# Placement of the PE warm-up matmuls in the recurrent layer's step loop

A Trainium2 kernel in raw Bass, reviewed for correctness before it was run.

## The reference

~~~python
import numpy as np
import jax
import jax.numpy as jnp
def _softmax(x, axis=-1):
    return jax.nn.softmax(x, axis=axis)
def _gelu(x):
    return jax.nn.gelu(x, approximate=True)
def _silu(x):
    return jax.nn.silu(x)
def _sigmoid(x):
    return jax.nn.sigmoid(x)
def _layernorm(x, axis=-1, eps=1e-05):
    m = jnp.mean(x, axis=axis, keepdims=True)
    v = jnp.var(x, axis=axis, keepdims=True)
    return (x - m) / jnp.sqrt(v + eps)
def _scatter_add(tgt, idx, src, axis=0):
    return tgt.at[idx].add(src)
def _segment_sum(src, seg, n):
    return jax.ops.segment_sum(src, seg, n)
kernel_name = 'mk_cond_resid_d2_seqx_r4_c0d4d3'
def setup_inputs(seed: int=0):
    np.random.seed(seed)
    _w = jnp.asarray
    def _rec_inputs():
        import jax
        import jax.numpy as jnp
        _rk = jax.random.key(seed)
        x = -0.0003929 + 0.9999 * jax.random.normal(jax.random.fold_in(_rk, 1), (64, 64, 256), jnp.float32)
        _lenS = 64 - jax.random.randint(jax.random.fold_in(_rk, 7), (64,), 0, max(1, 64 // 4) + 1, jnp.int32)
        _lenS2 = 64 - jax.random.randint(jax.random.fold_in(_rk, 8), (64,), 0, max(1, 64 // 4) + 1, jnp.int32)
        cond_1024 = 0.00782532 + 1.00527 * jax.random.normal(jax.random.fold_in(_rk, 11), (64, 256), jnp.float32)
        return (x, cond_1024)
    x, cond_1024 = _rec_inputs()
    def _L0_cond_setup():
        import jax, jax.numpy as jnp
        import numpy as np
        EPS = 1e-08
        key = jax.random.key(seed)
        ks = jax.random.split(key, 8)
        B, S, D, H = (8, 512, 256, 256)
        scale = 1.0 / np.sqrt(D)
        return {'input_seq': jax.random.normal(ks[0], (B, S, D), dtype=jnp.float32), 'initial_hidden': jax.random.normal(ks[1], (B, H), dtype=jnp.float32), 'W_f': jax.random.normal(ks[2], (H, D), dtype=jnp.float32) * scale, 'b_f': jnp.zeros((H,), dtype=jnp.float32), 'W_i': jax.random.normal(ks[3], (H, D), dtype=jnp.float32) * scale, 'b_i': jnp.zeros((H,), dtype=jnp.float32), 'W_h': jax.random.normal(ks[4], (H, D), dtype=jnp.float32) * scale, 'b_h': jnp.zeros((H,), dtype=jnp.float32)}
    _L0_cond_all = _L0_cond_setup()
    _L0_cond_in = {k: v for k, v in _L0_cond_all.items() if k in ('W_f', 'b_f', 'W_i', 'b_i', 'W_h', 'b_h')}
    del _L0_cond_all
    def _L1_cond_setup():
        import jax, jax.numpy as jnp
        import numpy as np
        N, T, D, H = (128, 128, 256, 256)
        key = jax.random.key(seed)
        k1, k2, k3, k4 = jax.random.split(key, 4)
        x = jax.random.normal(k1, (N, T, D), dtype=jnp.float32)
        h0 = jax.random.normal(k2, (N, H), dtype=jnp.float32)
        Wx = jax.random.normal(k3, (D, H), dtype=jnp.float32) / np.sqrt(D)
        Wh = jax.random.normal(k4, (H, H), dtype=jnp.float32) / np.sqrt(H)
        b = jnp.zeros((H,), dtype=jnp.float32)
        return {'x': x, 'h0': h0, 'Wx': Wx, 'Wh': Wh, 'b': b}
    _L1_cond_all = _L1_cond_setup()
    _L1_cond_in = {k: v for k, v in _L1_cond_all.items() if k in ('Wx', 'Wh', 'b')}
    del _L1_cond_all
    return {'x': x, 'cond_1024': cond_1024, 'L0_cond_W_f': _L0_cond_in['W_f'], 'L0_cond_b_f': _L0_cond_in['b_f'], 'L0_cond_W_i': _L0_cond_in['W_i'], 'L0_cond_b_i': _L0_cond_in['b_i'], 'L0_cond_W_h': _L0_cond_in['W_h'], 'L0_cond_b_h': _L0_cond_in['b_h'], 'L1_cond_Wx': _L1_cond_in['Wx'], 'L1_cond_Wh': _L1_cond_in['Wh'], 'L1_cond_b': _L1_cond_in['b']}
def reference(x, cond_1024, L0_cond_W_f, L0_cond_b_f, L0_cond_W_i, L0_cond_b_i, L0_cond_W_h, L0_cond_b_h, L1_cond_Wx, L1_cond_Wh, L1_cond_b):
    import jax
    import jax.numpy as jnp
    def _L0_cond_ref(input_seq, initial_hidden, W_f, b_f, W_i, b_i, W_h, b_h):
        import jax, jax.numpy as jnp
        import numpy as np
        EPS = 1e-08
        forget_gate = jax.nn.sigmoid(jnp.einsum('bsd,hd->bsh', input_seq, W_f) + b_f)
        input_gate = jax.nn.sigmoid(jnp.einsum('bsd,hd->bsh', input_seq, W_i) + b_i)
        gate_sum = forget_gate + input_gate + EPS
        forget_norm = forget_gate / gate_sum
        input_norm = input_gate / gate_sum
        candidate = jnp.einsum('bsd,hd->bsh', input_seq, W_h) + b_h
        new_info = input_norm * candidate
        log_ret = jnp.log(forget_norm + EPS)
        log_cumprod = jnp.cumsum(log_ret, axis=1)
        B, _, H = log_cumprod.shape
        padded = jnp.concatenate([jnp.zeros((B, 1, H), dtype=log_cumprod.dtype), log_cumprod], axis=1)
        scaling = jnp.exp(log_cumprod[:, -1:, :] - padded[:, :-1, :])
        hidden = jnp.cumsum(scaling * new_info, axis=1)
        hidden = hidden + jnp.exp(log_cumprod) * initial_hidden[:, None, :]
        return hidden
    def _L1_cond_ref(x, h0, Wx, Wh, b):
        import jax, jax.numpy as jnp
        import numpy as np
        N, T, D, H = (128, 128, 256, 256)
        xp = jnp.einsum('ntd,dh->nth', x, Wx) + b
        def step(prev_h, xp_t):
            next_h = jnp.tanh(xp_t + prev_h @ Wh)
            return (next_h, next_h)
        _, h = jax.lax.scan(step, h0, jnp.swapaxes(xp, 0, 1))
        return jnp.swapaxes(h, 0, 1)
    x = x + _L0_cond_ref(x, cond_1024, L0_cond_W_f, L0_cond_b_f, L0_cond_W_i, L0_cond_b_i, L0_cond_W_h, L0_cond_b_h)
    x = x + _L1_cond_ref(x, cond_1024, L1_cond_Wx, L1_cond_Wh, L1_cond_b)
    return x
_drawn_inputs = setup_inputs
def setup_inputs(seed=0):
    import zlib
    import numpy as np
    out = dict(_drawn_inputs(seed))
    spreads = {'L0_cond_b_f': (0.0, 0.8),
     'L0_cond_b_i': (0.0, 0.8),
     'L0_cond_b_h': (0.0, 0.8),
     'L1_cond_b': (0.0, 0.1)}
    factors = {}
    for name, (base, spread) in spreads.items():
        noise = np.random.default_rng([zlib.crc32(name.encode()), seed]).standard_normal(out[name].shape)
        drawn = base * np.exp(spread * noise) if base else spread * noise
        out[name] = jnp.asarray(drawn.astype(out[name].dtype))
    for name, factor in factors.items():
        out[name] = (out[name] * factor).astype(out[name].dtype)
    return out
~~~

## The kernel before

This version passed the check below.

~~~python
from contextlib import ExitStack
import concourse.bass as bass
from concourse import mybir
F32 = mybir.dt.float32
F32R = mybir.dt.float32r
BF16 = mybir.dt.bfloat16
ALU = mybir.AluOpType
ACT = mybir.ActivationFunctionType
P = 128
B = 64
S = 64
D = 256
HALVES = D // P
T = 8
NCH = S // T
COLS = T * B
RING = 4
SUF = 3
EPS = 1e-8
WARM_UP = 9
def build(nc, x, cond, w_f, b_f, w_i, b_i, w_h, b_h, wx, wh, b_x, out):
    with ExitStack() as ctx:
        def sb(name, shape, dt=F32):
            return ctx.enter_context(nc.sbuf_tensor(name, shape, dt))
        def sem(name):
            return ctx.enter_context(nc.semaphore(name))
        x_rows = sb("x_rows", [P, 2, T // 2 * D])
        o_rows = x_rows
        d_first = x_rows[:, 0, :].rearrange("p (a c) -> p a c", a=2)
        x_hi = sb("x_hi", [P, NCH, HALVES, COLS], F32R)
        x_lo = sb("x_lo", [P, NCH, HALVES, COLS], F32R)
        r_d = sb("r_d", [P, NCH + 1, HALVES, COLS])
        q_s = sb("q_s", [P, NCH, HALVES, COLS])
        den = sb("den", [P, RING, HALVES, COLS])
        suf = sb("suf", [P, SUF, HALVES, COLS])
        h_t = sb("h_t", [P, 2, HALVES, COLS])
        w_rows = h_t[:, :, :, :].rearrange("p n a c -> p (n a c)")[:, 0:3 * HALVES * D]\
            .rearrange("p (g a d) -> p g a d", g=3, a=HALVES)
        wt_hi = sb("wt_hi", [P, 3, HALVES, D], F32R)
        wt_lo = sb("wt_lo", [P, 3, HALVES, D], F32R)
        wx_f = sb("wx_f", [P, HALVES, D])
        wx_hi = sb("wx_hi", [P, HALVES, D], F32R)
        wx_lo = sb("wx_lo", [P, HALVES, D], F32R)
        wh_f = sb("wh_f", [P, HALVES, D])
        cond_rows = sb("cond_rows", [B, D])
        bias = sb("bias", [P, 3, HALVES])
        bx_rows = sb("bx_rows", [3, D])
        bx_rest = sb("bx_rest", [3, D])
        bx_part = sb("bx_part", [3, D], BF16)
        bx_part2 = sb("bx_part2", [3, D], BF16)
        bx_3 = sb("bx_3", [3, D], BF16)
        ones = sb("ones", [3, COLS], BF16)
        ident = sb("ident", [P, P])
        eps_col = sb("eps_col", [P, 1])
        first = sb("first", [P, 1])
        ps = ctx.enter_context(nc.psum_tensor("ps", [P, 8, COLS], F32))
        XT, CAND = 4, 6
        WT, H0T, WARM = (0, 6, 7), 3, 2
        x_landed = [sem(f"x_landed{q}") for q in range(2)]
        w_landed = [sem(f"w_landed{g}") for g in range(3)]
        cond_landed = sem("cond_landed")
        wx_landed = sem("wx_landed")
        wh_landed = sem("wh_landed")
        bias_landed = sem("bias_landed")
        bx_landed = sem("bx_landed")
        zeroed = sem("zeroed")
        ident_ready = sem("ident_ready")
        wt_in_psum = sem("wt_in_psum")
        wt_hi_ready = sem("wt_hi_ready")
        wt_lo_ready = sem("wt_lo_ready")
        h0_ready = sem("h0_ready")
        bx_step = sem("bx_step")
        bx_ready = sem("bx_ready")
        xt_in_psum = sem("xt_in_psum")
        x_hi_ready = sem("x_hi_ready")
        x_lo_ready = sem("x_lo_ready")
        gate_in_psum = sem("gate_in_psum")
        gate_ready = sem("gate_ready")
        den_ready = sem("den_ready")
        ln_ready = sem("ln_ready")
        inv_ready = sem("inv_ready")
        u_ready = sem("u_ready")
        u_first_ready = sem("u_first_ready")
        r_ready = sem("r_ready")
        r_last_ready = sem("r_last_ready")
        ones_ready = sem("ones_ready")
        suf_steps = sem("suf_steps")
        i_inv_ready = sem("i_inv_ready")
        i_inv_second_ready = sem("i_inv_second_ready")
        q_ready = sem("q_ready")
        q_last_ready = sem("q_last_ready")
        cand_in_psum = sem("cand_in_psum")
        w_ready = [sem(f"w_ready{a}") for a in range(HALVES)]
        w_first_ready = sem("w_first_ready")
        w_second_ready = sem("w_second_ready")
        cand_moved = sem("cand_moved")
        w_moved_ready = sem("w_moved_ready")
        s_steps = sem("s_steps")
        d_steps = sem("d_steps")
        x_sum_ready = sem("x_sum_ready")
        xd_ready = sem("xd_ready")
        x1_ready = sem("x1_ready")
        x1_hi_ready = sem("x1_hi_ready")
        x1_lo_ready = sem("x1_lo_ready")
        z_in_psum = sem("z_in_psum")
        h_ready = sem("h_ready")
        o_ready = sem("o_ready")
        o_in_psum = sem("o_in_psum")
        o_rows_ready = sem("o_rows_ready")
        o_last_ready = sem("o_last_ready")
        o_last_in_psum = sem("o_last_in_psum")
        o_last_rows_ready = sem("o_last_rows_ready")
        o_stored = [sem(f"o_stored{q}") for q in range(2)]
        def chunk_rows(tensor, c):
            return tensor[:, c * T:(c + 1) * T, :].rearrange("b (j k) d -> j b (k d)", j=2)
        def cols(t, n=1):
            return slice(t * B, (t + n) * B)
        def half_cols(th):
            return cols(th * T // 2, T // 2)
        def d_of(c):
            return d_first if c == 0 else r_d[:, c + 1]
        def last_out_psum(k):
            at = k % 2 * D if k < 2 else 0
            return ps[:, 4 * (NCH % 2) + (2, 2, 3, 0)[k], at:at + D]
        def chunk_of(n):
            return NCH - 1 - n
        CAND_ORDER = [7, 6, 5, 0, 4, 3, 1, 2]
        CAND_BANK = [CAND, CAND, CAND, XT, 0, 2, CAND, 0]
        EARLY_AFTER = {2: 0, 4: 1, 6: 2}
        EARLY = len(EARLY_AFTER)
        def split_after(c):
            if c == 0:
                return {1: (0, 1), 5: (1, 0), 6: (1, 1)}
            if c == 1:
                return {4: (2, 0), 5: (2, 1)}
            if c == 2:
                return {0: (3, 0), 1: (3, 1), 6: (4, 0), 7: (4, 1)}
            return {5: (c + 2, 0), 6: (c + 2, 1)} if c + 2 < NCH else {}
        OUT_STEPS = [(), (5, 6), (2, 3), (4, 5)]
        TRANSPOSES = [[0] * 16,
                      [0] * 9 + [2] * 4 + [0] * 3,
                      [0] * 3 + [2] * 4 + [0] * 9,
                      [0] * 7 + [2] * 4 + [0] * 5]
        PIECES = [[0] * 16,
                  [0] * 13 + [9, 6, 9],
                  [0] * 7 + [3] * 6 + [2] * 3,
                  [0] + [2] * 6 + [0] * 4 + [3, 2, 3, 2, 2]]
        MOVED = {4: x_rows[:, 1, :].rearrange("p (a c) -> p a c", a=2), 3: h_t[:, 1], 2: den[:, RING - 1]}
        MOVED_ORDER = [4, 3, 2]
        USED_ORDER = [3, 2, 4]
        block = ctx.enter_context(nc.Block())
        @block.sync
        def _(sp):
            def load_x(n):
                for j in range(2):
                    sp.dma_start(x_rows[j * B:(j + 1) * B, n % 2, :], chunk_rows(x, chunk_of(n))[j])\
                        .then_inc(x_landed[n % 2], 16)
            load_x(0)
            for g, w in enumerate((w_f, w_i)):
                sp.dma_start(w_rows[:, g, :, :], w.rearrange("(a p) d -> p a d", p=P)).then_inc(w_landed[g], 16)
            load_x(1)
            sp.dma_start(w_rows[:, 2, :, :], w_h.rearrange("(a p) d -> p a d", p=P)).then_inc(w_landed[2], 16)
            sp.dma_start(cond_rows[:, :], cond).then_inc(cond_landed, 16)
            sp.dma_start(wx_f[:, :, :], wx.rearrange("(a p) d -> p a d", p=P)).then_inc(wx_landed, 16)
            sp.dma_start(wh_f[:, :, :], wh.rearrange("(a p) d -> p a d", p=P)).then_inc(wh_landed, 16)
            for n in range(2, NCH):
                sp.wait_ge(xt_in_psum, n - 1)
                load_x(n)
            for c in range(NCH - 1):
                sp.wait_ge(o_rows_ready, 2 * c + 2)
                for j in range(2):
                    sp.dma_start(chunk_rows(out, c)[j], o_rows[j * B:(j + 1) * B, c % 2, :])\
                        .then_inc(o_stored[c % 2], 16)
            sp.wait_ge(o_rows_ready, 2 * NCH - 1)
            for k, part in ((1, slice(0, 3 * D)), (2, slice(3 * D, 4 * D))):
                sp.wait_ge(o_last_rows_ready, k)
                for j in range(2):
                    sp.dma_start(chunk_rows(out, NCH - 1)[j][:, part],
                                 o_rows[j * B:(j + 1) * B, (NCH - 1) % 2, part]).then_inc(o_stored[1], 16)
            sp.wait_ge(o_stored[0], 32 * (NCH // 2))
            sp.wait_ge(o_stored[1], 32 * (NCH // 2 + 1))
        @block.gpsimd
        def _(pool):
            nc.gpsimd.memset(ident[:, :], 0.0).then_inc(zeroed, 1)
            pool.wait_ge(zeroed, 1)
            nc.gpsimd.affine_select(out=ident[:, :], in_=ident[:, :], compare_op=ALU.not_equal, fill=1.0,
                                    base=0, pattern=[[-1, P]], channel_multiplier=1).then_inc(ident_ready, 1)
            def i_by_den(n):
                pool.wait_ge(inv_ready, n + 1)
                nc.gpsimd.tensor_tensor(q_s[:, chunk_of(n)], q_s[:, chunk_of(n)], den[:, n % RING], ALU.mult)\
                    .then_inc(i_inv_ready, 1)
            def q_chunk(n):
                pool.wait_ge(i_inv_ready, n + 1)
                pool.wait_ge(suf_steps, HALVES * T * (n + 1))
                nc.gpsimd.tensor_tensor(q_s[:, chunk_of(n)], q_s[:, chunk_of(n)], suf[:, n % SUF], ALU.mult)\
                    .then_inc(q_ready, 1)
            def x_sum(c):
                pool.wait_ge(x_lo_ready, NCH)
                if c >= RING:
                    pool.wait_ge(o_ready, 2 * (c - RING) + 2)
                else:
                    if c < 2:
                        pool.wait_ge(i_inv_ready, NCH - RING + c + 1)
                    elif c == 2:
                        pool.wait_ge(i_inv_second_ready, 1)
                    else:
                        pool.wait_ge(i_inv_ready, NCH - 1)
                    if c < RING - 1:
                        pool.wait_ge(u_ready, NCH - RING + c + 1)
                    else:
                        pool.wait_ge(u_first_ready, 1)
                if c == RING - 1:
                    pool.wait_ge(w_moved_ready, USED_ORDER.index(2) + 1)
                nc.gpsimd.tensor_tensor(den[:, c % RING], x_hi[:, c].bitcast(F32), x_lo[:, c].bitcast(F32),
                                        ALU.add).then_inc(x_sum_ready, 1)
            def d_half(c, th):
                for t in range(th * T // 2, (th + 1) * T // 2):
                    if c or t:
                        pool.wait_ge(d_steps, T * c + t)
                    before = d_of(c)[:, :, cols(t - 1)] if t else d_of(c - 1)[:, :, cols(T - 1)]
                    nc.gpsimd.tensor_tensor(d_of(c)[:, :, cols(t)], d_of(c)[:, :, cols(t)], before, ALU.mult)\
                        .then_inc(d_steps, 1)
                pool.wait_ge(x_sum_ready, c + 1)
                pool.wait_ge(d_steps, T * c + (th + 1) * T // 2)
                nc.gpsimd.tensor_tensor(den[:, c % RING, :, half_cols(th)], den[:, c % RING, :, half_cols(th)],
                                        d_of(c)[:, :, half_cols(th)], ALU.add).then_inc(xd_ready, 1)
            def plus_eps(n):
                c = chunk_of(n)
                pool.wait_ge(suf_steps, HALVES * T * (n + 1))
                nc.gpsimd.tensor_scalar(r_d[:, c + 1], r_d[:, c + 1], 1.0, EPS, ALU.mult, ALU.add).then_inc(r_ready, 1)
            i_by_den(0)
            for n in range(NCH - 3):
                i_by_den(n + 1)
                q_chunk(n)
                plus_eps(n)
            x_sum(0)
            pool.wait_ge(inv_ready, NCH)
            nc.gpsimd.tensor_tensor(r_d[:, 1], r_d[:, 1], den[:, (NCH - 1) % RING], ALU.mult).then_inc(u_first_ready, 1)
            i_by_den(NCH - 1)
            pool.wait_ge(r_last_ready, 1)
            pool.wait_ge(h0_ready, 2)
            d_half(0, 0)
            d_half(0, 1)
            x_sum(1)
            pool.wait_ge(r_last_ready, 3)
            d_half(1, 0)
            d_half(1, 1)
            pool.wait_ge(r_ready, NCH - 3)
            for c in range(2, NCH):
                x_sum(c)
                d_half(c, 0)
                d_half(c, 1)
        @block.scalar
        def _(act):
            act.wait_ge(ones_ready, 1)
            nc.scalar.activation(first[:, :], first[:, :], ACT.Sigmoid)
            with nc.allow_non_contiguous_dma(reason="bias vectors of 1 KB"):
                for g, b in enumerate((b_f, b_i, b_h)):
                    act.dma_start(bias[:, g, :], b.rearrange("(a p) -> p a", p=P)).then_inc(bias_landed, 16)
            for j in range(3):
                act.dma_start(bx_rows[j:j + 1, :], b_x.rearrange("(a n) -> a n", a=1)).then_inc(bx_landed, 16)
            def split_x(n):
                act.wait_ge(xt_in_psum, n + 1)
                nc.scalar.activation(x_hi[:, chunk_of(n)], ps[:, XT:XT + 2], ACT.Copy).then_inc(x_hi_ready, 1)
            def split_w(g):
                act.wait_ge(wt_in_psum, g + 1)
                nc.scalar.activation(wt_hi[:, g], ps[:, WT[g]].rearrange("p (a h) -> p a h", a=HALVES), ACT.Copy)\
                    .then_inc(wt_hi_ready, 1)
            def sigmoids(n):
                c = chunk_of(n)
                for g in range(2):
                    for a in range(HALVES):
                        act.wait_ge(gate_in_psum, 4 * n + 2 * g + a + 1)
                        to = (r_d[:, c + 1, a], q_s[:, c, a])[g]
                        nc.scalar.activation(to, ps[:, 2 * g + a], ACT.Sigmoid, bias=bias[:, g, a:a + 1])\
                            .then_inc(gate_ready, 1)
            def inverses(n):
                nc.scalar.preload_act_table_set("natural_log_exp_and_others")
                for k in range(n, n + 2):
                    act.wait_ge(den_ready, k + 1)
                    nc.scalar.activation(den[:, k % RING], den[:, k % RING], ACT.Ln).then_inc(ln_ready, 1)
                    if k == n and n + 3 < NCH:
                        split_x(n + 3)
                for k in range(n, n + 2):
                    act.wait_ge(ln_ready, k + 1)
                    nc.scalar.activation(den[:, k % RING], den[:, k % RING], ACT.Exp, scale=-1.0)\
                        .then_inc(inv_ready, 1)
            split_w(0)
            split_x(0)
            split_w(1)
            split_w(2)
            act.wait_ge(wt_in_psum, 4)
            for a in range(HALVES):
                nc.scalar.activation(r_d[:, 0, a, cols(T - 1)], ps[:, H0T, cols(a)], ACT.Copy).then_inc(h0_ready, 1)
            act.wait_ge(wx_landed, 16)
            nc.scalar.activation(wx_hi[:, :, :], wx_f[:, :, :], ACT.Copy).then_inc(wt_hi_ready, 1)
            act.wait_ge(bias_landed, 48)
            split_x(1)
            for n in range(0, NCH, 2):
                sigmoids(n)
                if n + 2 < NCH:
                    split_x(n + 2)
                sigmoids(n + 1)
                inverses(n)
            def tanh(c, t):
                if c >= 2 and t == 0:
                    act.wait_ge(o_ready, 2 * (c - 1))
                if c == 1 and t == 0:
                    act.wait_ge(w_moved_ready, USED_ORDER.index(3) + 1)
                for a in range(HALVES):
                    act.wait_ge(z_in_psum, HALVES * (T * c + t) + a + 1)
                    nc.scalar.activation(h_t[:, c % 2, a, cols(t)],
                                         ps[:, 4 * (c % 2) + 2 * a + t % 2, cols(t // 2)], ACT.Tanh)\
                        .then_inc(h_ready, 1)
            def split_x1(c, th):
                act.wait_ge(x1_ready, 2 * c + th + 1)
                nc.scalar.activation(x_hi[:, c, :, half_cols(th)], den[:, c % RING, :, half_cols(th)], ACT.Copy)\
                    .then_inc(x1_hi_ready, 1)
            def out_rows(c, part):
                act.wait_ge(o_in_psum, T // 2 * c + 2 * part + 2)
                if c == 1 and part == 0:
                    act.wait_ge(w_moved_ready, USED_ORDER.index(4) + 1)
                if c >= 2 and part == 0:
                    act.wait_ge(o_stored[c % 2], 32 * (c // 2))
                nc.scalar.activation(o_rows[:, c % 2, 2 * part * D:2 * (part + 1) * D],
                                     ps[:, 4 * (c % 2) + part], ACT.Copy).then_inc(o_rows_ready, 1)
            def move_candidate(c):
                for a in range(HALVES):
                    m = CAND_ORDER.index(c)
                    act.wait_ge(cand_in_psum, 2 * m + a + 1)
                    nc.scalar.activation(MOVED[c][:, a], ps[:, CAND_BANK[m] + a], ACT.Identity,
                                         bias=bias[:, 2, a:a + 1]).then_inc(cand_moved, 1)
            def plus_eps(c):
                if c:
                    act.wait_ge(suf_steps, HALVES * T * (NCH - c))
                else:
                    act.wait_ge(u_first_ready, 1)
                nc.scalar.activation(d_of(c), r_d[:, c + 1], ACT.Identity, bias=eps_col[:, 0:1])\
                    .then_inc(r_last_ready, 1)
            nc.scalar.preload_act_table_set("sigmoid_and_others")
            act.wait_ge(xt_in_psum, NCH)
            move_candidate(4)
            move_candidate(3)
            plus_eps(0)
            plus_eps(2)
            plus_eps(1)
            act.wait_ge(i_inv_ready, NCH - 1)
            act.wait_ge(u_first_ready, 1)
            move_candidate(2)
            split_x1(0, 0)
            for c in range(NCH):
                for t in range(T):
                    tanh(c, t)
                    if t in split_after(c):
                        split_x1(*split_after(c)[t])
                    if t in OUT_STEPS[min(c, 3)]:
                        out_rows(c - 1, OUT_STEPS[min(c, 3)].index(t))
            act.wait_ge(o_last_in_psum, 2)
            act.wait_ge(o_stored[(NCH - 1) % 2], 32 * ((NCH - 1) // 2))
            nc.scalar.activation(o_rows[:, (NCH - 1) % 2, 0:2 * D].rearrange("p (k d) -> p k d", k=2),
                                 ps[:, 4 * (NCH % 2) + 2].rearrange("p (k d) -> p k d", k=2), ACT.Copy)\
                .then_inc(o_rows_ready, 1)
        @block.vector
        def _(dve):
            def chunk_split(n):
                dve.wait_ge(x_hi_ready, n + 1)
                c = chunk_of(n)
                nc.vector.tensor_tensor(x_lo[:, c], ps[:, XT:XT + 2], x_hi[:, c].bitcast(F32), ALU.subtract)\
                    .then_inc(x_lo_ready, 1)
            def weight_split(g):
                dve.wait_ge(wt_hi_ready, g + 1)
                nc.vector.tensor_tensor(wt_lo[:, g], ps[:, WT[g]].rearrange("p (a h) -> p a h", a=HALVES),
                                        wt_hi[:, g].bitcast(F32), ALU.subtract).then_inc(wt_lo_ready, 1)
            def denominator(n):
                c = chunk_of(n)
                dve.wait_ge(gate_ready, 4 * n + 4)
                if n >= RING:
                    dve.wait_ge(i_inv_ready, n - RING + 1)
                nc.vector.scalar_tensor_tensor(den[:, n % RING], r_d[:, c + 1], EPS, q_s[:, c], ALU.add, ALU.add)\
                    .then_inc(den_ready, 1)
            def ratio(n):
                c = chunk_of(n)
                dve.wait_ge(inv_ready, n + 1)
                nc.vector.tensor_tensor(r_d[:, c + 1], r_d[:, c + 1], den[:, n % RING], ALU.mult).then_inc(u_ready, 1)
                dve.wait_ge(u_ready, n + 1)
            def suffix(n, t):
                c = chunk_of(n)
                k = T - 1 - t
                if n >= SUF and k == 0:
                    dve.wait_ge(q_ready, n - SUF + 1)
                for a in range(HALVES):
                    if n or k:
                        dve.wait_ge(suf_steps, HALVES * (T * n + k - 1) + a + 1)
                    after = suf[:, n % SUF, a, cols(t + 1)] if t < T - 1 else suf[:, (n - 1) % SUF, a, cols(0)]
                    nc.vector.scalar_tensor_tensor(suf[:, n % SUF, a, cols(t)], r_d[:, c + 1, a, cols(t)], EPS, after,
                                                   ALU.add, ALU.mult).then_inc(suf_steps, 1)
            def weighted(m, a):
                dve.wait_ge(cand_in_psum, 2 * m + a + 1)
                c = CAND_ORDER[m]
                if c >= 2:
                    dve.wait_ge(q_ready, NCH - c)
                else:
                    dve.wait_ge(q_last_ready, 3)
                ready = w_ready[a] if c >= 2 else w_second_ready
                nc.vector.scalar_tensor_tensor(q_s[:, c, a], ps[:, CAND_BANK[m] + a], bias[:, 2, a:a + 1], q_s[:, c, a],
                                               ALU.add, ALU.mult).then_inc(ready, 1)
            def weighted_first(th):
                dve.wait_ge(q_last_ready, 1 + th)
                for a in range(HALVES):
                    dve.wait_ge(cand_in_psum, 2 * CAND_ORDER.index(0) + a + 1)
                    nc.vector.scalar_tensor_tensor(q_s[:, 0, a, half_cols(th)],
                                                   ps[:, CAND_BANK[CAND_ORDER.index(0)] + a, half_cols(th)],
                                                   bias[:, 2, a:a + 1], q_s[:, 0, a, half_cols(th)],
                                                   ALU.add, ALU.mult).then_inc(w_first_ready, 1)
            def moved_product(c):
                dve.wait_ge(cand_moved, 2 * MOVED_ORDER.index(c) + 2)
                if c == 2:
                    dve.wait_ge(q_last_ready, 4)
                else:
                    dve.wait_ge(q_ready, NCH - c)
                nc.vector.tensor_tensor(q_s[:, c], q_s[:, c], MOVED[c], ALU.mult).then_inc(w_moved_ready, 1)
                dve.wait_ge(w_moved_ready, USED_ORDER.index(c) + 1)
            def i_by_den_second():
                dve.wait_ge(inv_ready, NCH - 1)
                nc.vector.tensor_tensor(q_s[:, 1], q_s[:, 1], den[:, chunk_of(1) % RING], ALU.mult)\
                    .then_inc(i_inv_second_ready, 1)
            def q_last(c, th=None):
                at = half_cols(th) if th is not None else slice(0, COLS)
                if c == 1:
                    dve.wait_ge(i_inv_second_ready, 1)
                else:
                    dve.wait_ge(i_inv_ready, NCH - 1 if c == 0 else NCH - c)
                dve.wait_ge(suf_steps, HALVES * T * NCH)
                nc.vector.tensor_tensor(q_s[:, c, :, at], q_s[:, c, :, at], suf[:, chunk_of(c) % SUF, :, at], ALU.mult)\
                    .then_inc(q_last_ready, 1)
            def prefix(c, t):
                if c == 0 and t == 0:
                    return
                for a in range(HALVES):
                    if c or t > 1:
                        dve.wait_ge(s_steps, HALVES * (T * c + t - 2) + a + 1)
                    before = q_s[:, c, a, cols(t - 1)] if t else q_s[:, c - 1, a, cols(T - 1)]
                    now = q_s[:, c, a, cols(t)]
                    nc.vector.tensor_tensor(now, now, before, ALU.add).then_inc(s_steps, 1)
            def first_layer(c, th):
                dve.wait_ge(s_steps, HALVES * (T * c + (th + 1) * T // 2 - 1))
                dve.wait_ge(xd_ready, 2 * c + th + 1)
                nc.vector.tensor_tensor(den[:, c % RING, :, half_cols(th)], den[:, c % RING, :, half_cols(th)],
                                        q_s[:, c, :, half_cols(th)], ALU.add).then_inc(x1_ready, 1)
            def x1_rest(c, th):
                dve.wait_ge(x1_hi_ready, 2 * c + th + 1)
                nc.vector.tensor_tensor(x_lo[:, c, :, half_cols(th)], den[:, c % RING, :, half_cols(th)],
                                        x_hi[:, c, :, half_cols(th)].bitcast(F32), ALU.subtract)\
                    .then_inc(x1_lo_ready, 1)
            def out_sum(c, th):
                dve.wait_ge(h_ready, HALVES * (T * c + (th + 1) * T // 2))
                if c >= 2 and th == 0:
                    dve.wait_ge(o_in_psum, T // 2 * (c - 1))
                to = suf[:, c % 2].rearrange("p a (k j b) -> p j a k b", j=2, k=T // 2)[:, th]
                x1 = den[:, c % RING, :, half_cols(th)].rearrange("p a (k b) -> p a k b", b=B)
                h = h_t[:, c % 2, :, half_cols(th)].rearrange("p a (k b) -> p a k b", b=B)
                nc.vector.tensor_tensor(to, x1, h, ALU.add).then_inc(o_ready, 1)
            def out_sum_last(k):
                c, t = NCH - 1, T // 2 + k
                dve.wait_ge(h_ready, HALVES * (T * c + t + 1))
                nc.vector.tensor_tensor(suf[:, c % 2, :, cols(2 * k + 1)], den[:, c % RING, :, cols(t)],
                                        h_t[:, c % 2, :, cols(t)], ALU.add).then_inc(o_last_ready, 1)
            nc.vector.memset(first[:, :], 0.0).then_inc(ones_ready, 1)
            nc.vector.memset(eps_col[:, :], EPS).then_inc(ones_ready, 1)
            nc.vector.memset(ones[:, :], 1.0).then_inc(ones_ready, 1)
            nc.vector.memset(suf[:, SUF - 1, :, cols(0)], 1.0).then_inc(ones_ready, 1)
            weight_split(0)
            chunk_split(0)
            weight_split(1)
            weight_split(2)
            dve.wait_ge(ones_ready, 4)
            def product(m):
                for a in range(HALVES):
                    weighted(m, a)
            def suffixes(n):
                for t in range(T - 1, -1, -1):
                    suffix(n, t)
            chunk_split(1)
            dve.wait_ge(wt_hi_ready, 4)
            nc.vector.tensor_tensor(wx_lo[:, :, :], wx_f[:, :, :], wx_hi[:, :, :].bitcast(F32), ALU.subtract)\
                .then_inc(wt_lo_ready, 1)
            steps = [0]
            def bx(ins):
                steps[0] += 1
                ins.then_inc(bx_step, 1)
                dve.wait_ge(bx_step, steps[0])
            dve.wait_ge(bx_landed, 48)
            dve.wait_ge(ident_ready, 1)
            bx(nc.vector.tensor_copy(bx_part[:, :], bx_rows[:, :]))
            bx(nc.vector.tensor_scalar(bx_3[:, :], bx_part[:, :], ident[0:3, 0:1], None, ALU.mult))
            rest = bx_rows
            for j in (1, 2):
                bx(nc.vector.tensor_tensor(bx_rest[:, :], rest[:, :], bx_part[:, :], ALU.subtract))
                bx(nc.vector.tensor_copy(bx_part[:, :], bx_rest[:, :]))
                bx(nc.vector.tensor_scalar(bx_part2[:, :], bx_part[:, :], ident[0:3, j:j + 1], None, ALU.mult))
                bx(nc.vector.tensor_tensor(bx_3[:, :], bx_3[:, :], bx_part2[:, :], ALU.add))
                rest = bx_rest
            nc.vector.tensor_copy(bx_part[:, :], bx_3[:, :]).then_inc(bx_ready, 1)
            for n in range(0, NCH, 2):
                if n:
                    ratio(n - 2)
                denominator(n)
                if n + 2 < NCH:
                    chunk_split(n + 2)
                if n:
                    suffixes(n - 2)
                if n >= 4:
                    product(n // 2 - 1)
                denominator(n + 1)
                if n + 3 < NCH:
                    chunk_split(n + 3)
                if n == 2:
                    product(0)
                if n:
                    ratio(n - 1)
                    suffixes(n - 1)
            ratio(NCH - 2)
            suffixes(NCH - 2)
            dve.wait_ge(u_first_ready, 1)
            suffixes(NCH - 1)
            for th in range(2):
                q_last(0, th)
                weighted_first(th)
                for t in range(th * T // 2, (th + 1) * T // 2):
                    if t == 1 or t == T // 2:
                        dve.wait_ge(w_first_ready, 2 * th + 2)
                    prefix(0, t)
                first_layer(0, th)
                if th == 1:
                    i_by_den_second()
                x1_rest(0, th)
            q_last(1)
            product(CAND_ORDER.index(1))
            dve.wait_ge(w_second_ready, 2)
            for t in range(T):
                prefix(1, t)
            for th in range(2):
                first_layer(1, th)
            for th in range(2):
                x1_rest(1, th)
            moved_product(3)
            q_last(2)
            moved_product(2)
            for c in range(NCH):
                if c > 1:
                    out_sum(c - 1, 1)
                if c in (1, 2):
                    for th in range(2):
                        x1_rest(c + 1, th)
                if c + 2 < NCH:
                    for t in range(T):
                        prefix(c + 2, t)
                    for th in range(2):
                        first_layer(c + 2, th)
                out_sum(c, 0)
                if c == 0:
                    out_sum(0, 1)
                    moved_product(4)
                if c >= 2 and c + 2 < NCH:
                    for th in range(2):
                        x1_rest(c + 2, th)
            for k in range(T // 2):
                out_sum_last(k)
            dve.wait_ge(o_stored[(NCH - 1) % 2], 32 * ((NCH - 1) // 2))
            for k in (2, 3):
                dve.wait_ge(o_last_in_psum, k + 1)
                nc.vector.tensor_copy(o_rows[:, (NCH - 1) % 2, k * D:(k + 1) * D], last_out_psum(k))\
                    .then_inc(o_last_rows_ready, 1)
        @block.tensor
        def _(pe):
            def transpose_w(g):
                pe.wait_ge(w_landed[g], 16)
                for dk in range(HALVES):
                    for a in range(HALVES):
                        last = nc.tensor.transpose(ps[:, WT[g], dk * D + a * P:dk * D + (a + 1) * P],
                                                   w_rows[:, g, a, dk * P:(dk + 1) * P], ident[:, :])
                last.then_inc(wt_in_psum, 1)
            def transpose_x(n):
                pe.wait_ge(x_landed[n % 2], 32 * (n // 2 + 1))
                if n:
                    pe.wait_ge(x_lo_ready, n)
                for k in range(T // 2):
                    for dk in range(HALVES):
                        to = ps[:, XT + dk].rearrange("p (j k b) -> p k j b", j=2, k=T // 2)[:, k]
                        last = nc.tensor.transpose(to, x_rows[:, n % 2, k * D + dk * P:k * D + (dk + 1) * P],
                                                   ident[:, :])
                last.then_inc(xt_in_psum, 1)
            def split_products(to, w_hi, w_lo, c, dk, a, at, start=False, stop=False):
                rows = slice(a * P, (a + 1) * P)
                for n, (w, v) in enumerate(((w_lo, x_hi), (w_hi, x_lo), (w_hi, x_hi))):
                    last = nc.tensor.matmul(to, w[:, dk, rows], at(v[:, c, dk]), start=start and n == 0,
                                            stop=stop and n == 2, skip_group_check=True)
                return last
            def all_cols(v):
                return v
            def gates(n):
                pe.wait_ge(x_hi_ready, n + 1)
                pe.wait_ge(x_lo_ready, n + 1)
                for g in range(2):
                    if n == 0:
                        pe.wait_ge(wt_lo_ready, g + 1)
                    if n == 0 and g == 1:
                        pe.wait_ge(h0_ready, 2)
                    for a in range(HALVES):
                        if n:
                            pe.wait_ge(gate_ready, 4 * (n - 1) + 2 * g + a + 1)
                        for dk in range(HALVES):
                            last = split_products(ps[:, 2 * g + a], wt_hi[:, g], wt_lo[:, g], chunk_of(n), dk, a,
                                                  all_cols, dk == 0, dk == 1)
                        last.then_inc(gate_in_psum, 1)
            def candidate(m):
                if m == 0:
                    pe.wait_ge(wt_lo_ready, 3)
                if m > EARLY:
                    pe.wait_ge(gate_ready, 4 * NCH)
                before = max((k for k in range(m) if CAND_BANK[k] == CAND_BANK[m]), default=None)
                for a in range(HALVES):
                    if before is not None:
                        if CAND_ORDER[before] in MOVED:
                            pe.wait_ge(cand_moved, 2 * MOVED_ORDER.index(CAND_ORDER[before]) + a + 1)
                        else:
                            pe.wait_ge(w_ready[a], before + 1)
                    for dk in range(HALVES):
                        last = split_products(ps[:, CAND_BANK[m] + a], wt_hi[:, 2], wt_lo[:, 2], CAND_ORDER[m], dk, a,
                                              all_cols, dk == 0, dk == 1)
                    last.then_inc(cand_in_psum, 1)
            pe.wait_ge(ident_ready, 1)
            for _ in range(WARM_UP):
                nc.tensor.matmul(ps[:, WARM, 0:P], ident[:, :], ident[:, :], start=True, stop=True,
                                 skip_group_check=True)
            transpose_w(0)
            transpose_x(0)
            transpose_w(1)
            transpose_w(2)
            pe.wait_ge(cond_landed, 16)
            for a in range(HALVES):
                last = nc.tensor.transpose(ps[:, H0T, cols(a)], cond_rows[:, a * P:(a + 1) * P], ident[0:B, 0:B])
            last.then_inc(wt_in_psum, 1)
            for n in range(NCH):
                if n + 1 < NCH:
                    transpose_x(n + 1)
                gates(n)
                if n in EARLY_AFTER:
                    candidate(EARLY_AFTER[n])
            for m in range(EARLY, NCH):
                candidate(m)
            def project_bias(c, bank, n, first=True):
                a = bank // 2
                nc.tensor.matmul(ps[:, 4 * (c % 2) + bank, n], bx_part[:, a * P:(a + 1) * P], ones[:, 0:n.stop - n.start],
                                 start=first, stop=False, skip_group_check=True)
            def project_product(c, bank, part, pair, steps):
                a, par = bank // 2, bank % 2
                w, v = ((wx_lo, x_hi), (wx_hi, x_hi), (wx_hi, x_lo))[pair]
                moving = v[:, c, part].rearrange("p (s r b) -> p r s b", r=2, b=B)[:, par, steps]
                nc.tensor.matmul(ps[:, 4 * (c % 2) + bank, steps.start * B:steps.stop * B],
                                 w[:, part, a * P:(a + 1) * P], moving, start=False, stop=False, skip_group_check=True)
            def project(c, i):
                bank, part, pair = (2, 3, 0, 1)[i // 6], i // 3 % 2, i % 3
                if i % 6 == 0:
                    project_bias(c, bank, cols(0, T // 2))
                project_product(c, bank, part, pair, slice(0, T // 2))
            def project_bank(c, bank, pairs, steps, first=True):
                if 0 in pairs:
                    project_bias(c, bank, slice(steps.start * B, steps.stop * B), first)
                for part in range(HALVES):
                    for pair in pairs:
                        project_product(c, bank, part, pair, steps)
            def step_part(c, t, dk, a):
                if c or t:
                    before = h_t[:, (c - (t == 0)) % 2, dk, cols((t - 1) % T)]
                else:
                    before = r_d[:, 0, dk, cols(T - 1)]
                return nc.tensor.matmul(ps[:, 4 * (c % 2) + 2 * a + t % 2, cols(t // 2)],
                                        wh_f[:, dk, a * P:(a + 1) * P], before, start=False, stop=dk == 1,
                                        skip_group_check=True)
            def transpose_out(c, i):
                k, a = i // HALVES, i % HALVES
                if i == 0:
                    pe.wait_ge(o_ready, 2 * c + 2)
                at = k % 2 * D + a * P
                last = nc.tensor.transpose(ps[:, 4 * (c % 2) + k // 2, at:at + P],
                                           suf[:, c % 2, a, k * P:(k + 1) * P], ident[:, :])
                if a == HALVES - 1:
                    last.then_inc(o_in_psum, 1)
            def keep_warm(bank, count, n, at=0, start=True):
                for _ in range(count):
                    nc.tensor.matmul(ps[:, bank, at:at + n], wt_hi[:, 0, 0, 0:P], x_hi[:, NCH - 1, 0, 0:n],
                                     start=start, stop=True, skip_group_check=True)
            def transpose_last(k):
                if k == 0:
                    pe.wait_ge(o_ready, 2 * (NCH - 1) + 1)
                    pe.wait_ge(o_rows_ready, 2 * (NCH - 1))
                pe.wait_ge(o_last_ready, k + 1)
                for a in range(HALVES):
                    last = nc.tensor.transpose(last_out_psum(k)[:, a * P:(a + 1) * P],
                                               suf[:, (NCH - 1) % 2, a, k * P:(k + 1) * P], ident[:, :])
                last.then_inc(o_last_in_psum, 1)
            def between(c, slot):
                if c == 0:
                    if slot in (3, 11, 13):
                        keep_warm(1 - slot // 2 % 2, 2, P, at=D, start=False)
                    if slot in (0, 1):
                        project_bank(0, 1 + 2 * slot, (0, 1, 2), first_half)
                    for bank in {5: (1,), 7: (0, 2), 9: (3,)}.get(slot, ()):
                        pe.wait_ge(x1_lo_ready, 2)
                        project_bank(0, bank, (0, 1, 2), second_half, False)
                    if slot == 15:
                        pe.wait_ge(w_first_ready, 4)
                        pe.wait_ge(w_second_ready, 2)
                        pe.wait_ge(x1_hi_ready, 4)
                        for bank in (0, 2):
                            project_bank(1, bank, (0, 1), slice(0, T // 2))
                        pe.wait_ge(x1_lo_ready, 4)
                        for bank in (0, 2):
                            project_bank(1, bank, (2,), slice(0, T // 2))
                if c == 1 and slot in (0, 1):
                    project_bank(1, 1 + 2 * slot, (0, 1, 2), slice(0, T // 2))
                kind = min(c, 3)
                transposes, pieces = TRANSPOSES[kind], PIECES[kind] if c + 1 < NCH else [0] * 2 * T
                idle = not transposes[slot] and not pieces[slot] and slot % 2 and slot < 2 * T - 2
                if c > 1 and idle or c == 1 and idle and slot > 1:
                    keep_warm(4 * ((c + 1) % 2) + 3, 2, P)
                if c == NCH - 1 and slot in (14, 15):
                    transpose_last(slot - 14)
                done = sum(transposes[:slot])
                for i in range(done, done + transposes[slot]):
                    transpose_out(c - 1, i)
                done = sum(pieces[:slot])
                for i in range(done, done + pieces[slot]):
                    if i == 0:
                        pe.wait_ge(x1_lo_ready, 2 * (c + 1) + 2)
                    if i in (12, 18):
                        pe.wait_ge(o_rows_ready, 2 * (c - 1) + i // 6 - 1)
                    project(c + 1, i)
            pe.wait_ge(cand_moved, 4)
            for k in range(T * (NCH - 2) + 1, T * NCH + 1):
                pe.wait_ge(suf_steps, HALVES * k)
                keep_warm(2, 2, COLS)
            for done, count in ((q_last_ready, 1), (w_first_ready, 2), (s_steps, 2), (s_steps, 4), (x1_ready, 1),
                                (x1_hi_ready, 1)):
                pe.wait_ge(done, count)
                keep_warm(2, 2, COLS)
            pe.wait_ge(cand_moved, 2 * len(MOVED))
            pe.wait_ge(wt_lo_ready, 4)
            pe.wait_ge(bx_ready, 1)
            pe.wait_ge(wh_landed, 16)
            first_half, second_half = slice(0, T // 4), slice(T // 4, T // 2)
            pe.wait_ge(x1_hi_ready, 1)
            for bank in (0, 2):
                project_bank(0, bank, (0, 1), first_half)
            pe.wait_ge(x1_lo_ready, 1)
            for bank in (0, 2):
                project_bank(0, bank, (2,), first_half)
            for c in range(NCH):
                for t in range(T):
                    if c or t:
                        pe.wait_ge(h_ready, HALVES * (T * c + t) - 1)
                    step_part(c, t, 0, 0)
                    step_part(c, t, 0, 1)
                    between(c, 2 * t)
                    if c or t:
                        pe.wait_ge(h_ready, HALVES * (T * c + t))
                    step_part(c, t, 1, 0).then_inc(z_in_psum, 1)
                    step_part(c, t, 1, 1).then_inc(z_in_psum, 1)
                    between(c, 2 * t + 1)
            transpose_last(2)
            transpose_last(3)
_INS = ['x', 'cond_1024', 'L0_cond_W_f', 'L0_cond_b_f', 'L0_cond_W_i', 'L0_cond_b_i', 'L0_cond_W_h', 'L0_cond_b_h',
        'L1_cond_Wx', 'L1_cond_Wh', 'L1_cond_b']
def kernel(**inputs):
    import numpy as np
    import concourse.bacc as bacc
    from concourse.bass_utils import run_bass_kernel_spmd
    nc = bacc.Bacc("TRN2", target_bir_lowering=False, num_devices=1)
    arrays, args = {}, []
    for name in _INS:
        a = np.ascontiguousarray(inputs[name])
        arrays[f"in_{name}"] = a
        args.append(nc.dram_tensor(f"in_{name}", a.shape, mybir.dt.from_np(a.dtype), kind="ExternalInput").ap())
    out = nc.dram_tensor("out_x", (B, S, D), F32, kind="ExternalOutput").ap()
    build(nc, *args, out)
    result = run_bass_kernel_spmd(nc, [arrays], core_ids=[0])
    return result.results[0]["out_x"]
~~~

## The change

The change keeps the PE clock warm through the tanh recurrence with one uniform rule in place of a set of hand-picked idle slots. Each step after the first issues a single 256-column dummy matmul just before PE waits for the previous step's tanh, so the wait is filled with array work. The dummy goes to columns 256 to 511 of a bank whose lower half holds the step sums. It uses `start=False`, so it clears no written-bits of the projections that wait there.

~~~diff
--- before.py
+++ after.py
@@ -701,10 +701,8 @@
                                                suf[:, (NCH - 1) % 2, a, k * P:(k + 1) * P], ident[:, :])
                 last.then_inc(o_last_in_psum, 1)
             def between(c, slot):
                 if c == 0:
-                    if slot in (3, 11, 13):
-                        keep_warm(1 - slot // 2 % 2, 2, P, at=D, start=False)
                     if slot in (0, 1):
                         project_bank(0, 1 + 2 * slot, (0, 1, 2), first_half)
                     for bank in {5: (1,), 7: (0, 2), 9: (3,)}.get(slot, ()):
                         pe.wait_ge(x1_lo_ready, 2)
@@ -721,11 +719,8 @@
                 if c == 1 and slot in (0, 1):
                     project_bank(1, 1 + 2 * slot, (0, 1, 2), slice(0, T // 2))
                 kind = min(c, 3)
                 transposes, pieces = TRANSPOSES[kind], PIECES[kind] if c + 1 < NCH else [0] * 2 * T
-                idle = not transposes[slot] and not pieces[slot] and slot % 2 and slot < 2 * T - 2
-                if c > 1 and idle or c == 1 and idle and slot > 1:
-                    keep_warm(4 * ((c + 1) % 2) + 3, 2, P)
                 if c == NCH - 1 and slot in (14, 15):
                     transpose_last(slot - 14)
                 done = sum(transposes[:slot])
                 for i in range(done, done + transposes[slot]):
@@ -758,8 +753,9 @@
                 project_bank(0, bank, (2,), first_half)
             for c in range(NCH):
                 for t in range(T):
                     if c or t:
+                        keep_warm(4 * (c % 2) + 2 + (t + 1) % 2, 1, D, at=D, start=False)
                         pe.wait_ge(h_ready, HALVES * (T * c + t) - 1)
                     step_part(c, t, 0, 0)
                     step_part(c, t, 0, 1)
                     between(c, 2 * t)
~~~

## The check

The check is the build for the chip, then a run in the instruction-level simulator with its race detector on. The run must end, and the outputs must be finite and agree with the reference within bounds. The ways it can end:

A. it passes
B. a data race: two accesses to the same memory (SBUF, PSUM or DRAM) that nothing orders, a PSUM bank conflict among them
C. a semaphore race: a wait that different increments can meet, or an increment or clear that is not ordered with a wait and can change what the wait sees
D. deadlock or hang: instructions wait on each other for ever, whether the build finds the cycle, the simulator stops, or the run times out
E. NaN or inf turns up in an output or on the way
F. wrong values: finite, but they differ from the reference by more than the check allows
G. a read of memory that was never written or still holds another tile's data, or an access out of bounds
H. the build refuses the kernel: no space, an operand or instruction that the hardware rules do not allow, or a check of the builder such as low-precision accumulation
I. the chip stops the program with an error

## The review, before the run

**What the new matmul touches.** `keep_warm(4 * (c % 2) + 2 + (t + 1) % 2, 1, D, at=D, start=False)` writes columns 256:512 of one PSUM bank. It reads `wt_hi[:, 0, 0, 0:P]` and `x_hi[:, NCH - 1, 0, 0:256]`. It runs before `pe.wait_ge(h_ready, HALVES * (T * c + t) - 1)`, so at that point PE knows only that the tanh of step t-2 has finished.

**PSUM bank (doubtful).** Step t-1 is the one in flight.
- Its a=1 sum is in bank `4 * (c % 2) + 2 + (t - 1) % 2`, which equals the dummy's bank for every t >= 1.
- At (c,t) = (0,1) the dummy writes bank 2. `tanh(0, 0)` with a=1 reads bank 2, columns 0:64, once `z_in_psum` reaches 2. That increment comes from the matmul just before the dummy, and slot 1's projection between them goes to bank 3.
- The dummy waits for nothing from this tanh, and the tanh waits for nothing from the dummy.
- The columns are disjoint, but the Trainium skill's PSUM page says a PE write and a ScalarE read collide per bank and 32-partition quadrant, whatever the columns.
- The removed code used the opposite parity (`1 - slot // 2 % 2`: bank 0 at slot 3, where t=1 is in flight) or the other chunk's group of four banks. `2 + t % 2` would have been ordered: that bank's tanh, of step t-2, is covered by the `h_ready` wait inside step t-1.
- At t=0 the bank is 3 or 7 of the new chunk's group, with no reader in flight. For c=1, bank 7's last candidate was read under `w_second_ready`, awaited in slot 15.

**SBUF operand `x_hi[:, 7]` (doubtful).** ScalarE overwrites this block with `split_x1(7, 0)`, which `split_after(5)` places after `tanh(5, 5)`.
- Its waits are `x1_ready >= 15` and, through that tanh, the `z_in_psum` increments of (5,5).
- PE's dummy at (5,6) follows those increments and precedes the wait for `h_ready >= 91`, so it can read columns 0:256 while ScalarE writes exactly those columns.
- The dummy at (5,7) is ordered after the split. PE has then passed `o_rows_ready >= 10` in slot 13, which is `out_rows(4, 1)`, and the split comes before it in ScalarE's order.
- The old code issued no warm matmul in chunks 3 to 6, because `TRANSPOSES[3]` and `PIECES[3]` leave no odd idle slot. In chunk 7 the split was already covered by the `x1_lo_ready >= 16` wait made in chunk 6.
- This race does not depend on the bank rule.

**Checked and safe.**
- Written-bits: `start=False` clears none, so the partial sums in columns 0:256 survive, and the second-half projections of chunk 0 still find clear bits.
- Nothing reads the dummy's output. `transpose_out` and `out_rows` use banks 0 and 1 of a group. The last outputs use banks 2, 3 and 0 of group 0, while chunk 7's dummies are in group 1.
- `wt_hi[:, 0]` is not written during the recurrence.
- Bounds: 256 + 256 = 512 columns is exactly one bank, and dtypes are those of the older dummies.
- Semaphores: the dummy neither waits nor increments, so counts and progress are unchanged.
- Numerics: accumulated dummy sums stay finite and unused, so outputs should still match.

The least trustworthy place is the new `keep_warm` line, for its bank parity and for its moving operand. Either access alone is unordered, and both ought to be reported although the numbers would come out right.

Chances: A 4%, B 92%, C 1%, D 0.5%, E 0.5%, F 1%, G 0.5%, H 0.5%, I 0%.

Forecast: B

## The result

The version failed with a data race.

~~~text
PsumBankConflict: PSUM bank conflict (core 0): Activation READ(ps) and the earlier PE WRITE(ps) both use PSUM bank 2, partitions 0-31, and nothing orders them: the earlier instruction is PE instruction #452 and engine Activation is only synchronized with PE instructions through #444. Two engines may not access one 2048-byte PSUM bank within the same 32-partition quadrant at the same time, reads included and whether or not their bytes overlap (here partitions 0-127 on PE and 0-127 on Activation): the bank is one single-ported RAM per partition and the hardware does not arbitrate. On trn2 the NEFF runs to completion and NRT reports TRAINIUM_NC_ERROR_TYPE_PSUM_COLLISION (NRT_EXEC_COMPLETED_WITH_ERR, code 1004), a colliding read can return corrupted data and a colliding Activation or DVE write is mostly dropped; measured for every pairing of a PE write, an Activation read or write and a DVE read or write in one block, clean across quadrants and across banks. Order the two with a semaphore wait, or put them on different banks. (neuron-cc's scheduler fences such pairs, in a pass concourse does not run; Tile serializes the accesses to each PSUM bank.)
Prior Instruction I-2217 :  PE Matmult out=[dt.float32@ps_set+1280:[[4096, 128], [1, 256]]] in=[dt.float32r@x_hi_set+7168:[[8192, 128], [1, 256]], dt.float32r@wt_hi_set:[[1536, 128], [1, 128]]] start_tensor_calc=False stop_tensor_calc=True tile_size=(128, 128) tile_position=(0, 0) 
Current Instruction I-531 : ACT Activation wait:S[z_in_psum]>=2 out=[dt.float32@h_t_set+512:[[2048, 128], [1, 64]]] in=[dt.float32@ps_set+1024:[[4096, 128], [1, 64]], 0, 1, 0] func=ActivationFunctionType.Tanh  update:S[h_ready]++1
~~~

## The repair

A later version passed the same check. Against the failing version:

~~~diff
--- before.py
+++ after.py
@@ -689,7 +689,8 @@
                     last.then_inc(o_in_psum, 1)
             def keep_warm(bank, count, n, at=0, start=True):
                 for _ in range(count):
-                    nc.tensor.matmul(ps[:, bank, at:at + n], wt_hi[:, 0, 0, 0:P], x_hi[:, NCH - 1, 0, 0:n],
+                    nc.tensor.matmul(ps[:, bank, at:at + n], wt_hi[:, 0, 0, 0:P],
+                                     wt_hi[:, 1].rearrange("p a d -> p (a d)")[:, 0:n],
                                      start=start, stop=True, skip_group_check=True)
             def transpose_last(k):
                 if k == 0:
@@ -754,7 +755,7 @@
             for c in range(NCH):
                 for t in range(T):
                     if c or t:
-                        keep_warm(4 * (c % 2) + 2 + (t + 1) % 2, 1, D, at=D, start=False)
+                        keep_warm(4 * (c % 2) + 2 + t % 2, 1, D, at=D, start=False)
                         pe.wait_ge(h_ready, HALVES * (T * c + t) - 1)
                     step_part(c, t, 0, 0)
                     step_part(c, t, 0, 1)
~~~

## Which parts matter

Each of these was run through the same check:

- only the part of the repair at lines 692 to 692 (from `nc.tensor.matmul(ps[:, bank, at:at + n], wt_hi[:, 0, 0, 0:P], x_hi[:, `) of the failing version: failed with a data race, as before
- only the part of the repair at lines 757 to 757 (from `keep_warm(4 * (c % 2) + 2 + (t + 1) % 2, 1, D, at=D, start=False)`) of the failing version: failed with a data race ("RaceCondition: Single-core race (core 0) / WRITE(x_hi) without proper synchronization with prior op READ(x_hi) which is PE instruction #903, but this WRITE is only synchronized with PE instructions through #898. / Prior Instruction I-2785 :  PE Matmult out=[dt.float32@ps_set+3328:[[4096, 128], [1, 256]]] in=[dt.float32r@x_hi_set+7168:[[8192, 128], [1, 256]], dt.float32r@wt_hi_set:[[1536, 128], [1, 128]]] start_tensor_calc=False stop_tensor_calc=True tile_size=(128, 128) tile_position=(0, 0) ")

## Why

The fault is one line:

`keep_warm(4 * (c % 2) + 2 + (t + 1) % 2, 1, D, at=D, start=False)`

It issues a dummy matmul before PE waits for the previous step's tanh. Two of its accesses are unordered against ScalarE: the PSUM bank it writes and the SBUF block it streams.

**The bank.** The first dummy runs at c=0, t=1, so its bank is 0 + 2 + 0 = 2. The tool shows its output at `ps_set+1280`, which is 2·512 + 256: bank 2 from column 256. The ScalarE read is at `ps_set+1024`, bank 2 from column 0. It writes `h_t_set+512` and waits `S[z_in_psum]>=2`, so it is `tanh(0, 0)` with a=1.

The instruction numbers fit. The step matmul that makes the second `z_in_psum` increment is #444. Slot 1 then projects into bank 3: one bias matmul and six products, #445 to #451. The dummy is #452. The tanh waits only for #444, and the dummy comes before PE waits for that tanh. By reading, every t >= 1 has the same parity error: step t-1 left its a=1 sum in bank `2 + (t - 1) % 2` of the group.

**The moving operand.** `keep_warm` streams `x_hi[:, NCH - 1, 0, 0:n]`. ScalarE overwrites that block with `split_x1(7, 0)`, issued after `tanh(5, 5)`. The run with only line 757 repaired stopped on exactly this.
- Counting on from #444, chunk 0 ends at #528, and chunks 1 to 4 end at 618, 694, 770 and 846.
- In chunk 5 the last step matmul of t=5 is #898.
- Slot 11 adds three products and one bias, #899 to #902.
- The dummy at (5,6) is therefore #903, in bank 4 + 2 + 0 = 6. Its output `ps_set+3328` is 6·512 + 256, and its input `x_hi_set+7168` is chunk 7.

The latest PE work the split is ordered after is the `z_in_psum` increments of (5,5), hence "only synchronized with PE instructions through #898".

**The repair.** Both lines are needed; each alone failed with a data race.
- Line 757 changes the parity to `t % 2`. The previous reader of that bank in the chunk is `tanh(c, t-2)`. PE has already passed `h_ready >= HALVES * (T * c + t - 1)` in trip t-1, which covers it. The next reader, `tanh(c, t)`, waits for a step matmul issued after the dummy.
- Line 692 streams `wt_hi[:, 1]` instead. That tensor is written only in the set-up phase, before the gates use it, so no write is left to race with.

Both lines remove the unordered access rather than hide it. Line 692 also changes the operand of the dummies issued before the recurrence. No run shown says those needed it, and by reading they did not. The deleted idle-slot calls were not restored, so their absence is not what failed.

The runs stop at the first report. They do not show how many later trips collide.

## On a chip

Yes for the bank: the Trainium skill's page "PSUM — Partial Sum Buffer" says a PE write and a ScalarE read of one bank and quadrant at the same time raise `PSUM_COLLISION`, end the run with status 1004 and can give the reader wrong data, which here could corrupt a tanh input when the two overlap. For the `x_hi` race the code suggests no wrong output, since the dummy is the one reader of the block not ordered with the split and nothing reads what the dummy writes; no chip run is shown for either.

## The review in hindsight

The forecast was right, and two steps decided it. The first put the dummy's bank beside the bank of the step in flight: at (0,1) both are bank 2, and the review named the very tanh and the `z_in_psum` count of 2 that the tool reported. The second followed the moving operand to its late writer, `split_x1(7, 0)`, and placed the race at (5,6); the run with only the bank line repaired confirmed it by instruction number. The parity it gave as ordered, `2 + t % 2`, is the one the repair uses.

One real flaw: it closes with "although the numbers would come out right" and lists numerics as safe. It had just cited the PSUM page on the collision, and that page also says colliding reads mostly get wrong data. By reading, the claim holds for the `x_hi` race; it does not hold for the bank conflict on a chip.

## What to carry to other kernels

A dummy matmul has real operands: check the bank it writes against the reader in flight, and the block it streams against every later writer. When such filler moves ahead of a wait, work out which completions the engine has already observed there, because the wait below it does not hold the filler back. Between two engines, disjoint columns do not make a PSUM access safe; the unit is bank and quadrant. After one race is explained, keep looking: here each half of the repair alone still failed.
